# A change to a kernel

A Trainium2 kernel in Tile for eight cores. Each change is traced through the code before it is run; then its result is given, and at the end why.

## The inputs

From the reference program:

~~~python
kernel_name = 'mk_flamingo_gated_d1_seqx_r4_a3a7af'
~~~

The reference program's inputs, by name, type and shape, before any split over the cores:

~~~text
x: bfloat16 [16, 256, 256]
ctx_1024: bfloat16 [16, 256, 256]
g_xattn: bfloat16 [1]
g_ffn: bfloat16 [1]
L0_xattn_wq: bfloat16 [256, 256]
L0_xattn_wk: bfloat16 [256, 256]
L0_xattn_wv: bfloat16 [256, 256]
L0_ffn_Wg: bfloat16 [8, 256]
L0_ffn_W1: bfloat16 [8, 704, 256]
L0_ffn_W2: bfloat16 [8, 704, 256]
L0_ffn_W3: bfloat16 [8, 256, 704]
~~~

## The kernel

This version passes the check below.

~~~python
import concourse.bass as bass
from concourse import mybir
from concourse.dve_ops import TENSOR_MUL_SAT, TENSOR_SCALAR_MUL_SAT
from concourse.libnrt import ArmIdentity, fabric_of
F32 = mybir.dt.float32
BF = mybir.dt.bfloat16
FH = mybir.dt.float16
I32 = mybir.dt.int32
U32 = mybir.dt.uint32
AF = mybir.ActivationFunctionType
ALU = mybir.AluOpType
AX = mybir.AxisListType
ET = mybir.EngineType
GROUPS = [list(range(8))]
BIG = 3.0e38
def input_shard_spec():
    ax = ("core_a", "core_b", "hbm")
    return {
        "x": (ax, None, None),
        "ctx_1024": (ax, None, None),
        "L0_ffn_W1": (ax, None, None),
        "L0_ffn_W2": (ax, None, None),
        "L0_ffn_W3": (ax, None, None),
    }
def chip_arms():
    arms = {}
    for k in range(128):
        a = ArmIdentity(k, n=128)
        arms[a.logical] = a
    return arms
def kernel(tc, ins, outs):
    nc = tc.nc
    x_d, c_d = ins["x"], ins["ctx_1024"]
    w1_d, w2_d, w3_d = ins["L0_ffn_W1"], ins["L0_ffn_W2"], ins["L0_ffn_W3"]
    out_d = outs[0]
    V, A, G, T, SP = nc.vector, nc.scalar, nc.gpsimd, nc.tensor, nc.sync
    arms, fab = chip_arms(), fabric_of(None)
    def root_of(arm):
        t = arms[arm.logical - arm.logical % 8].pa
        return t, fab.reachable_engines(arm.pa.rid, arm.pa.se_id, t.rid, t.se_id)
    with tc.sbuf_pool(name="sb", bufs=1) as sb, tc.psum_pool(name="ps", bufs=1) as pp:
        def tl(name, shape, dt, **kw):
            return sb.tile(shape, dt, name=name, **kw)
        bank = [pp.tile([128, 512], F32, name=f"bank{i}") for i in range(8)]
        def bv(i, dt=F32):
            return bank[i][:] if dt == F32 else bank[i][:].bitcast(dt)
        cyc = [0, 1, 2, 3, 4, 5]
        def nxt():
            i = cyc.pop(0)
            cyc.append(i)
            return i
        with tc.manual_schedule(engines={ET.PE, ET.Activation, ET.DVE, ET.Pool}):
            wc = tl("wc", [128, 11, 256], BF, tag="r3")
            w3 = tl("w3", [128, 2, 704], BF, tag="r0")
            gx = tl("gx", [128, 2], BF)
            wg = tl("wg", [8, 256], BF)
            def warm(n, i=None):
                for _ in range(n):
                    T.matmul(bv(7)[:, 64:512] if i is None else bv(i), lhsT=zz[:, 0:128], rhs=zz[:, 0:448 if i is None else 512], start=True, stop=True)
            wqk = tl("wqk", [128, 3, 2, 256], BF, tag="r2")
            xb = tl("xb", [128, 2, 2, 256], BF)
            cb = tl("cb", [128, 2, 2, 256], BF)
            SP.dma_start(out=wc[:, 1:6, :], in_=w1_d[0, 0:640, :].rearrange("(p j) d -> p j d", j=5))
            A.dma_start(out=wc[0:64, 0, :], in_=w1_d[0, 640:704, :])
            SP.dma_start(out=wc[64:128, 0, :], in_=w2_d[0, 640:704, :])
            A.dma_start(out=wg[:], in_=ins["L0_ffn_Wg"][:, :])
            for i, nm in ((1, "L0_xattn_wk"), (0, "L0_xattn_wq")):
                (A, SP)[i].dma_start(out=wqk[:, i, :, :], in_=ins[nm][:, :].rearrange("(t p) h -> p t h", p=128))
            SP.dma_start(out=cb[:].rearrange("p b j d -> p b (j d)"), in_=c_d[:, :, :].rearrange("b (p j) d -> p b (j d)", j=2))
            A.dma_start(out=xb[:].rearrange("p b j d -> p b (j d)"), in_=x_d[:, :, :].rearrange("b (p j) d -> p b (j d)", j=2))
            A.dma_start(out=wc[:, 6:11, :], in_=w2_d[0, 0:640, :].rearrange("(p j) d -> p j d", j=5))
            A.dma_start(out=wqk[:, 2, :, :], in_=ins["L0_xattn_wv"][:, :].rearrange("(t p) h -> p t h", p=128))
            SP.dma_start(out=w3[:], in_=w3_d[0, :, :].rearrange("(t p) h -> p t h", p=128))
            cs, xs = [cb[:, b] for b in range(2)], [xb[:, b] for b in range(2)]
            idb = tl("idb", [128, 128], BF)
            idh = tl("idh", [128, 128], FH)
            ones = tl("ones", [128, 128], BF)
            tri = tl("tri", [128, 128], BF)
            io256 = tl("io256", [128, 256], BF)
            io512 = tl("io512", [128, 512], FH)
            io8 = tl("io8", [128, 8], F32)
            iof = tl("iof", [128, 512], F32, tag="q1")
            zz = tl("zz", [128, 512], BF)
            mh = tl("mh", [128, 4], F32)
            z8 = tl("z8", [128, 8], F32)
            ci = tl("ci", [128, 4], I32)
            wT = tl("wT", [128, 22, 128], BF)
            w3T = tl("w3T", [128, 6, 2, 128], BF)
            WT1 = tl("WT1", [128, 8, 1536], BF)
            WT2 = tl("WT2", [128, 8, 1280], BF)
            W3 = tl("W3", [128, 8, 1536], BF)
            ev = tl("ev", [128, 8, 2, 2, 256], BF)
            V.memset(zz[:], 0.0)
            V.memset(mh[:], -0.5)
            V.memset(z8[:], 0.0)
            for i, v in enumerate((1, 2, 256, 768)):
                V.memset(ci[:, i:i + 1], v)
            G.memset(ones[:], 1.0)
            G.affine_select(out=idb[:], in_=ones[:], compare_op=ALU.is_equal, fill=0.0, base=0,
                            pattern=[[1, 128]], channel_multiplier=-1)
            G.memset(w3T[64:128, 5, :, :], 0.0)
            G.dma_start(out=gx[:, 0:1], in_=ins["g_xattn"][:].unsqueeze(0).broadcast_to([128, 1]))
            G.dma_start(out=gx[:, 1:2], in_=ins["g_ffn"][:].unsqueeze(0).broadcast_to([128, 1]))
            G.tensor_copy(out=idh[:], in_=idb[:])
            G.affine_select(out=tri[:], in_=ones[:], compare_op=ALU.is_ge, fill=0.0, base=0,
                            pattern=[[1, 128]], channel_multiplier=-1)
            for i in range(6):
                T.matmul(bv(i), lhsT=zz[:, 0:128], rhs=zz[:], start=True, stop=True)
            gs = tl("gs", [8, 1], F32)
            wgc = tl("wgc", [8, 256], F32)
            wgh = tl("wgh", [8, 2, 256], BF)
            wgT = tl("wgT", [128, 2, 2, 8], BF)
            V.tensor_reduce(out=gs[:], in_=wg[:], axis=AX.X, op=ALU.add)
            V.tensor_scalar(out=gs[:], in0=gs[:], scalar1=-1.0 / 256, scalar2=None, op0=ALU.mult)
            V.tensor_scalar(out=wgc[:], in0=wg[:], scalar1=gs[:], scalar2=None, op0=ALU.add)
            V.tensor_copy(out=wgh[:, 0, :], in_=wgc[:])
            V.tensor_tensor(out=wgh[:, 1, :], in0=wgc[:], in1=wgh[:, 0, :], op=ALU.subtract)
            th = tl("th", [128, 2], F32)
            A.activation(out=th[:], in_=gx[:], func=AF.Tanh)
            wcoll = tc.collective(replica_groups=GROUPS, shared_outs=[WT1[:], WT2[:], W3[:]], sems=3, stream="w")
            wcc = wcoll.__enter__()
            def w_tr(blocks, p):
                for i, (t, j) in enumerate(blocks):
                    T.transpose(p[:, i * 128:(i + 1) * 128], wc[:, j, t * 128:(t + 1) * 128], idb[:])
            def w_out(eng, o0, n, p):
                eng(out=wT[:, o0:o0 + n, :].rearrange("p j q -> p (j q)"), in_=p[:, 0:n * 128])
            w_tr([(0, 0), (1, 0)] + [(0, j) for j in range(1, 6)], bv(0, BF))
            w_out(V.tensor_copy, 0, 7, bv(0, BF))
            w_tr([(1, j) for j in range(1, 6)], bv(1, BF))
            w_out(V.tensor_copy, 7, 5, bv(1, BF))
            winc1 = wcc.remote_dma_broadcast_einops(
                WT1[:], wT[:, 0:12, :].rearrange("p j q -> p (j q)"), remote_sem=wcc.sems[0], repeat="R p f -> S p R f")
            G.memset(ev[:].rearrange("p a b c d -> p (a b c d)").bitcast(F32), 0.0)
            wqkT = tl("wqkT", [128, 3, 2, 256], BF, tag="r1")
            cx = [tl(f"cx{b}", [128, 2, 2, 2, 128], BF) for b in range(2)]
            def tr_qkv(i, p):
                for ht in range(2):
                    for dt in range(2):
                        T.transpose(p[:, ht * 256 + dt * 128: ht * 256 + dt * 128 + 128],
                                    wqk[:, i, dt, ht * 128:(ht + 1) * 128], idb[:])
            def tr_cx(b, p):
                for w, src in enumerate((cs[b], xs[b])):
                    for dt in range(2):
                        for j in range(2):
                            o = ((w * 2 + dt) * 2 + j) * 128
                            T.transpose(p[:, o:o + 128], src[:, j, dt * 128:(dt + 1) * 128], idb[:])
            def cx_out(b, w, p):
                A.copy(out=cx[b][:, w, :, :, :].rearrange("p t j q -> p (t j q)"), in_=p[:, w * 512:w * 512 + 512])
            for i in (1, 0):
                tr_qkv(i, bv(2, BF)[:, i * 512:(i + 1) * 512])
            V.tensor_copy(out=wqkT[:, 0:2, :, :].rearrange("p i a b -> p (i a b)"), in_=bv(2, BF))
            warm(1, 6)
            for hl in range(2):
                for dt in range(2):
                    T.transpose(bv(6, BF)[:, (hl * 2 + dt) * 8:(hl * 2 + dt) * 8 + 8], wgh[:, hl, dt * 128:(dt + 1) * 128], idb[0:8, 0:8])
            V.tensor_copy(out=wgT[:].rearrange("p a b c -> p (a b c)"), in_=bv(6, BF)[:, 0:32])
            tr_cx(0, bv(3, BF))
            cx_out(0, 0, bv(3, BF))
            cx_out(0, 1, bv(3, BF))
            warm(1, 7)
            pm = [bv(m)[:, 0:256] for m in (1, 2)]
            for m in range(2):
                for k in range(2):
                    T.matmul(pm[m], lhsT=wqkT[:, 1, k, m * 128:(m + 1) * 128], rhs=wqkT[:, 0, k, :], start=k == 0, stop=k == 1)
            w_tr([(0, j) for j in range(6, 11)], bv(0, BF))
            w_tr([(1, j) for j in range(6, 11)], bv(7, BF))
            tr_cx(1, bv(4, BF))
            tr_qkv(2, bv(5, BF)[:, 0:512])
            st = tl("st", [128, 4, 6], F32)
            mv = tl("mv", [128, 4, 2], F32)
            rs = tl("rs", [128, 4], F32)
            ms = tl("ms", [128, 2], F32)
            Mh = tl("Mh", [128, 2, 2, 256], BF, tag="q0")
            def x_stat(*qs):
                for q in qs:
                    V.bn_stats(out=st[:, q, :], in_=xs[q // 2][:, q % 2, :])
            def x_agg(b):
                for q in (b * 2, b * 2 + 1):
                    V.bn_aggr(out=mv[:, q, :], in_=st[:, q, :])
            def x_rs(b):
                r = rs[:, b * 2:b * 2 + 2]
                V.tensor_scalar(out=r, in0=mv[:, b * 2:b * 2 + 2, 1], scalar1=1e-5, scalar2=None, op0=ALU.add)
                G.tensor_tensor(out=r, in0=r, in1=mh[:, 0:2], op=ALU.pow)
            x_stat(0)
            for m in range(2):
                V.tensor_reduce(out=ms[:, m:m + 1], in_=pm[m], axis=AX.X, op=ALU.add)
            V.tensor_scalar(out=ms[:], in0=ms[:], scalar1=-1.0 / 256, scalar2=None, op0=ALU.mult)
            for m in range(2):
                A.activation(out=Mh[:, 0, m, :], in_=pm[m], func=AF.Identity, bias=ms[:, m:m + 1])
            w_out(V.tensor_copy, 12, 5, bv(0, BF))
            for m in range(2):
                V.scalar_tensor_tensor(out=Mh[:, 1, m, :], in0=pm[m], scalar=ms[:, m:m + 1],
                                       in1=Mh[:, 0, m, :], op0=ALU.add, op1=ALU.subtract)
            cx_out(1, 0, bv(4, BF))
            A.copy(out=wqkT[:, 2, :, :].rearrange("p a b -> p (a b)"), in_=bv(5, BF)[:, 0:512])
            w_out(V.tensor_copy, 17, 5, bv(7, BF))
            winc2 = wcc.remote_dma_broadcast_einops(
                WT2[:], wT[:, 12:22, :].rearrange("p j q -> p (j q)"), remote_sem=wcc.sems[1], repeat="R p f -> S p R f")
            x_stat(1)
            x_agg(0)
            x_rs(0)
            x_stat(2)
            GW = [tl(f"GW{b}", [128, 2, 2, 256], BF) for b in range(2)]
            vv = [tl(f"vv{b}", [128, 2, 256], FH) for b in range(2)]
            pGv = []
            for b in range(2):
                pG = bv((0, 5)[b])
                for m in range(2):
                    n = 0
                    for hl in range(2):
                        for k in range(2):
                            T.matmul(pG[:, m * 256:(m + 1) * 256], lhsT=Mh[:, hl, k, m * 128:(m + 1) * 128],
                                     rhs=cx[b][:, 0, k, :, :].rearrange("p j q -> p (j q)"), start=n == 0, stop=n == 3)
                            n += 1
                pGv.append(pG.rearrange("p (m d) -> p m d", m=2))
                A.copy(out=GW[b][:, 0, :, :], in_=pGv[b])
                if b == 0:
                    cx_out(1, 1, bv(4, BF))
            def gw_lo(b):
                V.tensor_tensor(out=GW[b][:, 1, :, :], in0=pGv[b], in1=GW[b][:, 0, :, :], op=ALU.subtract)
            gw_lo(0)
            Pt = [tl(f"P{b}", [128, 2, 256], FH) for b in range(2)]
            nb = [tl(f"nb{b}", [128, 2], F32) for b in range(2)]
            sm = [tl(f"sm{b}", [128, 2], F32) for b in range(2)]
            wu = tl("wu", [128, 2, 16], BF)
            vw = [tl(f"vw{b}", [128, 2, 2, 8], FH) for b in range(2)]
            def logits(b):
                pl = [bv(i)[:, 0:256] for i in ((1, 2), (5, 0))[b]]
                for hl in range(2):
                    for j in range(2):
                        for k in range(2):
                            T.matmul(pl[j], lhsT=cx[b][:, 1, k, j, :], rhs=GW[b][:, hl, k, :], start=hl + k == 0, stop=hl + k == 2)
                return pl
            def s_red(b, pl, j):
                V.tensor_reduce(out=nb[b][:, j:j + 1], in_=pl[j], axis=AX.X, op=ALU.max)
            def s_exp(b, pl, j):
                V.scalar_tensor_tensor(out=nb[b][:, j:j + 1], in0=nb[b][:, j:j + 1], scalar=-1.0,
                                       in1=rs[:, b * 2 + j:b * 2 + j + 1], op0=ALU.mult, op1=ALU.mult)
                A.activation(out=Pt[b][:, j, :], in_=pl[j], func=AF.Exp, bias=nb[b][:, j:j + 1],
                             scale=rs[:, b * 2 + j:b * 2 + j + 1], accum_out=sm[b][:, j:j + 1])
            def vw_evac(b):
                ps = bv(6 + b)
                V.tensor_copy(out=vw[b][:, 0, :, :].rearrange("p j e -> p (j e)"), in_=ps[:, 0:16])
                V.tensor_tensor(out=vw[b][:, 1, :, :].rearrange("p j e -> p (j e)"), in0=ps[:, 0:16],
                                in1=vw[b][:, 0, :, :].rearrange("p j e -> p (j e)"), op=ALU.subtract)
            pu = bv(6)[:, 128:144]
            for m in range(2):
                n = 0
                for k in range(2):
                    for hl in range(2):
                        T.matmul(pu[:, m * 8:m * 8 + 8], lhsT=wqkT[:, 2, k, m * 128:(m + 1) * 128], rhs=wgT[:, hl, k, :],
                                 start=n == 0, stop=n == 3)
                        n += 1
            V.tensor_copy(out=wu[:, 0, :], in_=pu)
            V.tensor_tensor(out=wu[:, 1, :], in0=pu, in1=wu[:, 0, :], op=ALU.subtract)
            x_stat(3)
            pl0 = logits(0)
            s_red(0, pl0, 0)
            x_agg(1)
            s_exp(0, pl0, 0)
            x_rs(1)
            G.iota(iof[:], pattern=[[1, 512]], base=1, channel_multiplier=0,
                   allow_small_or_imprecise_dtypes=True)
            G.tensor_scalar(out=io8[:], in0=iof[:, 0:8], scalar1=-1.0, scalar2=None, op0=ALU.add)
            G.tensor_copy(out=io256[:], in_=iof[:, 0:256])
            G.tensor_copy(out=io512[:], in_=iof[:])
            gw_lo(1)
            s_red(0, pl0, 1)
            s_exp(0, pl0, 1)
            pv = [bv(3 + b) for b in range(2)]
            for b in range(2):
                for j in range(2):
                    for k in range(2):
                        T.matmul(pv[b][:, j * 256:(j + 1) * 256], lhsT=cx[b][:, 0, k, j, :], rhs=wqk[:, 2, k, :], start=k == 0, stop=k == 1)
            def vv_out(b):
                A.copy(out=vv[b][:].rearrange("p j d -> p (j d)"), in_=pv[b])
            vv_out(0)
            for b in range(2):
                ps = bv(6 + b)
                for j in range(2):
                    n = 0
                    for k in range(2):
                        for hl in range(2):
                            T.matmul(ps[:, j * 8:j * 8 + 8], lhsT=cx[b][:, 0, k, j, :], rhs=wu[:, hl, k * 8:k * 8 + 8], start=n == 0, stop=n == 3)
                            n += 1
            pl1 = logits(1)
            w3p, w3q = bv(2, BF), bv(1, BF)[:, 512:1024]
            def w3_tr(js):
                for j in js:
                    for dt in range(2):
                        o = (j * 2 + dt) * 128
                        if j < 4:
                            T.transpose(w3p[:, o:o + 128], w3[:, dt, 0:640].rearrange("p (q j) -> p j q", j=5)[:, j, :], idb[:])
                        elif j == 4:
                            T.transpose(w3q[:, o - 1024:o - 896], w3[:, dt, 0:640].rearrange("p (q j) -> p j q", j=5)[:, j, :], idb[:])
                        else:
                            T.transpose(w3q[0:64, o - 1024:o - 896], w3[:, dt, 640:704], idb[:])
            def w3_out(a, n):
                if a < 4:
                    A.copy(out=w3T[:, a:a + n, :, :].rearrange("p j t q -> p (j t q)"), in_=w3p[:, a * 256:(a + n) * 256])
                else:
                    A.copy(out=w3T[:, 4, :, :].rearrange("p t q -> p (t q)"), in_=w3q[:, 0:256])
                    A.copy(out=w3T[0:64, 5, :, :].rearrange("p t q -> p (t q)"), in_=w3q[0:64, 256:512])
            def w3_send():
                wi = wcc.remote_dma_broadcast_einops(
                    W3[:], w3T[:].rearrange("p j t q -> p (j t q)"), remote_sem=wcc.sems[2], repeat="R p f -> S p R f")
                wcc.wait_inc(wcc.sems[0], winc1, acquire=[WT1[:]])
                wcc.wait_inc(wcc.sems[1], winc2, acquire=[WT2[:]])
                wcc.wait_inc(wcc.sems[2], wi, acquire=[W3[:]])
                wcoll.__exit__(None, None, None)
            PT = [tl(f"PT{b}", [128, 2, 2, 128], FH) for b in range(2)]
            x1 = [tl(f"x1_{b}", [128, 2, 256], F32) for b in range(2)]
            xtb = [tl(f"xtb{b}", [128, 2, 256], BF) for b in range(2)]
            S = [tl(f"S{b}", [128, 2, 8, 256], BF) for b in range(2)]
            rank = [tl(f"rank{b}", [128, 24], F32) for b in range(2)]
            oh = [tl(f"oh{b}", [128, 2, 2, 8], BF) for b in range(2)]
            wts = [tl(f"wts{b}", [128, 2, 2], F32) for b in range(2)]
            po_ = [None, None]
            mx8 = [tl(f"mx8{b}", [128, 2, 8], F32) for b in range(2)]
            ix8 = [tl(f"ix8{b}", [128, 2, 8], U32) for b in range(2)]
            msk = [tl(f"msk{b}", [128, 2, 8], BF) for b in range(2)]
            posm = [tl(f"posm{b}", [128, 2, 8], F32) for b in range(2)]
            st2 = [tl(f"st2{b}", [128, 2, 6], F32) for b in range(2)]
            mv2 = [tl(f"mv2{b}", [128, 2, 2], F32) for b in range(2)]
            rs2 = [tl(f"rs2{b}", [128, 2], F32) for b in range(2)]
            nbm = [tl(f"nbm{b}", [128, 2], F32) for b in range(2)]
            nbi = [tl(f"nbi{b}", [128, 2, 8], I32) for b in range(2)]
            bas = [tl(f"bas{b}", [128, 8], F32) for b in range(2)]
            def st_scale(b, j):
                V.reciprocal(out=sm[b][:, j:j + 1], in_=sm[b][:, j:j + 1])
                V.tensor_scalar(out=Pt[b][:, j, :], in0=Pt[b][:, j, :], scalar1=sm[b][:, j:j + 1], scalar2=th[:, 0:1],
                                op0=ALU.mult, op1=ALU.mult)
            pPT = bv(1, FH)[:, 0:512]
            def st_tr(b, j):
                for kt in range(2):
                    T.transpose(pPT[:, j * 256 + kt * 128:j * 256 + kt * 128 + 128], Pt[b][:, j, kt * 128:(kt + 1) * 128], idh[:])
            def st_pt(b, j, eng):
                eng(out=PT[b][:, j, :, :].rearrange("p a c -> p (a c)"), in_=pPT[:, j * 256:j * 256 + 256])
            def st_pv(b):
                po = bv((3, 5)[b]).rearrange("p (j d) -> p j d", j=2)
                po_[b] = po
                ps = bv(6 + b)
                for j in range(2):
                    o = ps[:, 16 + j * 8:24 + j * 8]
                    n = 0
                    for k in range(2):
                        for hl in range(2):
                            T.matmul(o, lhsT=cx[b][:, 1, k, j, :], rhs=wgT[:, hl, k, :], start=n == 0, stop=False)
                            n += 1
                    for kt in range(2):
                        for hl in range(2):
                            n += 1
                            T.matmul(o, lhsT=PT[b][:, j, kt, :], rhs=vw[b][:, hl, kt, :], start=False, stop=n == 8)
                for j in range(2):
                    T.matmul(po[:, j, :], lhsT=idb[:], rhs=xs[b][:, j, :], start=True, stop=False)
                    for kt in range(2):
                        T.matmul(po[:, j, :], lhsT=PT[b][:, j, kt, :], rhs=vv[b][:, kt, :], start=False, stop=kt == 1)
            def st_top(b):
                ps = bv(6 + b)
                for j in range(2):
                    V.max(out=mx8[b][:, j, :], in_=ps[:, 16 + j * 8:24 + j * 8])
                for j in range(2):
                    V.max_index(out=ix8[b][:, j, :], in_max=mx8[b][:, j, :], in_values=ps[:, 16 + j * 8:24 + j * 8])
            def st_oh(b):
                V.tensor_tensor(out=oh[b][:], in0=io8[:].unsqueeze(1).unsqueeze(1).broadcast_to([128, 2, 2, 8]),
                                in1=ix8[b][:, :, 0:2].unsqueeze(3).broadcast_to([128, 2, 2, 8]), op=ALU.is_equal)
                V.tensor_tensor(out=msk[b][:], in0=oh[b][:, :, 0, :], in1=oh[b][:, :, 1, :], op=ALU.add)
            def st_rank(b):
                ps = bv(6 + b)
                T.matmul(ps[:, 32:40], lhsT=tri[:], rhs=msk[b][:, 0, :], start=True, stop=True)
                T.matmul(ps[:, 40:48], lhsT=tri[:], rhs=msk[b][:, 1, :], start=True, stop=False)
                T.matmul(ps[:, 40:48], lhsT=ones[:], rhs=msk[b][:, 0, :], start=False, stop=True)
                for j in range(2):
                    T.matmul(ps[:, 48:56], lhsT=ones[:], rhs=msk[b][:, j, :], start=j == 0, stop=j == 1)
            def st_stat(b):
                for j in range(2):
                    V.bn_stats(out=st2[b][:, j, :], in_=po_[b][:, j, :])
            def st_agg(b):
                for j in range(2):
                    V.bn_aggr(out=mv2[b][:, j, :], in_=st2[b][:, j, :])
                V.tensor_scalar(out=rs2[b][:], in0=mv2[b][:, :, 1], scalar1=1e-5, scalar2=None, op0=ALU.add)
                G.tensor_tensor(out=rs2[b][:], in0=rs2[b][:], in1=mh[:, 0:2], op=ALU.pow)
            def st_pos(b):
                ps = bv(6 + b)
                V.tensor_tensor(out=posm[b][:], in0=ps[:, 32:48].rearrange("p (j e) -> p j e", j=2), in1=msk[b][:], op=ALU.mult)
                V.tensor_scalar(out=nbi[b][:, 0, :], in0=ps[:, 48:56], scalar1=1.0, scalar2=None, op0=ALU.max)
            def st_rcopy(b):
                A.copy(out=rank[b][:], in_=bv(6 + b)[:, 32:56])
            def st_nbm(b):
                V.scalar_tensor_tensor(out=nbm[b][:], in0=mv2[b][:, :, 0], scalar=-1.0, in1=rs2[b][:], op0=ALU.mult, op1=ALU.mult)
            def st_xtb(b, js=(0, 1)):
                for j in js:
                    A.activation(out=xtb[b][:, j, :], in_=po_[b][:, j, :], func=AF.Identity, bias=nbm[b][:, j:j + 1], scale=rs2[b][:, j:j + 1])
            def st_x1(b):
                A.copy(out=x1[b][:], in_=po_[b])
            def st_bas(b):
                cnt = rank[b][:, 16:24]
                V.tensor_tensor_scan(out=bas[b][:], data0=cnt, data1=z8[:], initial=0.0, op0=ALU.add, op1=ALU.add)
                V.tensor_tensor(out=bas[b][:], in0=bas[b][:], in1=cnt, op=ALU.subtract)
                V.tensor_copy(out=nbi[b][:, 1, :], in_=bas[b][:])
                V.scalar_tensor_tensor(out=wts[b][:], in0=mx8[b][:, :, 0:2], scalar=th[:, 1:2],
                                       in1=rs2[b][:].unsqueeze(2).broadcast_to([128, 2, 2]), op0=ALU.mult, op1=ALU.mult)
            def st_S(b, eng, es):
                for e in es:
                    for j in range(2):
                        eng.tensor_scalar(out=S[b][:, j, e, :], in0=io256[:], scalar1=posm[b][:, j, e:e + 1], scalar2=None, op0=ALU.is_equal)
            why = "a group has 256 tokens and 512 pairs"
            _, cr = nc.values_load_multi_w_load_instructions(
                ci[0:1, 0:4], engines=(ET.PE, ET.Activation, ET.DVE), min_val=1, max_val=768, skip_runtime_bounds_check_because=why)
            c1, c2, c256, c768 = cr
            def load_regs(b, row, engines, lo, hi):
                r = []
                for i in range(2):
                    _, q = nc.values_load_multi_w_load_instructions(
                        nbi[b][0:1, row, i * 4:i * 4 + 4], engines=engines, min_val=lo, max_val=hi, skip_runtime_bounds_check_because=why)
                    r += list(q)
                return r
            def set_shapes(b, en):
                n = load_regs(b, 0, (en.engine,), 1, 256)
                for i in (0, 4):
                    if en is T:
                        T.move_shape([T.shape_register(b * 8 + i + q) for q in range(4)],
                                     [[(c1, n[i + q]), (c1, c1), (c1, c1), (c1, c1)] for q in range(4)])
                    else:
                        en.move_shape([en.shape_register(b * 16 + i + q) for q in range(4)],
                                      [[(c1, n[i + q]), (c256, c2), (c1, c1), (c1, c1)] for q in range(4)])
                        en.move_shape([en.shape_register(b * 16 + 8 + i + q) for q in range(4)],
                                      [[(c1, n[i + q]), (c768, c2), (c1, c1), (c1, c1)] for q in range(4)])
            hp = [tl(f"h{e}", [128, 6, 3, 256], BF, tag=f"r{e}") for e in range(4)]
            hs = [hp[e // 3][:, :, e % 3, :] for e in range(12)]
            yT = [tl(f"yT{b}", [128, 2, 768], BF) for b in range(2)]
            Sw = [tl(f"Sw{b}", [128, 2, 2, 512], BF, tag="Sw") for b in range(2)]
            swT = [tl(f"swT{b}", [128, 4, 2, 128], BF, tag=f"q{b}") for b in range(2)]
            yv = [tl(f"yv{b}", [128, 4, 256], BF) for b in range(2)]
            pos = [tl(f"pos{b}", [128, 2, 2], F32) for b in range(2)]
            tmp = tl("tmp", [128, 2, 2, 8], F32)
            xgs = {}
            def gather(g, e, bk=None, full=False):
                Rn = T.shape_register(g * 8 + e)
                p = bv(nxt() if bk is None else bk).rearrange("p (t n) -> p t n", t=2)
                for dt in range(2):
                    for j in range(2):
                        T.matmul(p[:, dt, :].shape_from_register(Rn), lhsT=xtb[g][:, j, dt * 128:(dt + 1) * 128],
                                 rhs=S[g][:, j, e, :].shape_from_register(Rn), start=j == 0, stop=j == 1)
                xg = tl("xg", [128, 2, 256], BF, tag="xg", bufs=8)
                R = A.shape_register(g * 16 + e)
                if full:
                    A.copy(out=xg[:], in_=p)
                else:
                    A.activation(out=xg[:].shape_from_register(R), in_=p.shape_from_register(R), func=AF.Copy)
                xgs[g, e] = xg
            def ffn_m(g, e, up):
                Rn = T.shape_register(g * 8 + e)
                xg = xgs[g, e]
                h = hs[(g * 8 + e) % 12]
                for pr in range(3):
                    p = bv(nxt()).rearrange("p (q n) -> p q n", q=2)
                    for q in range(2):
                        i = pr * 2 + q
                        for k in range(2):
                            if i == 5:
                                lw = WT1[:, e, k * 128 + 64 * up:k * 128 + 64 * up + 128]
                            elif up:
                                lw = WT2[:, e, (k * 5 + i) * 128:(k * 5 + i + 1) * 128]
                            else:
                                lw = WT1[:, e, (2 + k * 5 + i) * 128:(3 + k * 5 + i) * 128]
                            T.matmul(p[:, q, :].shape_from_register(Rn), lhsT=lw, rhs=xg[:, k, :].shape_from_register(Rn), start=k == 0, stop=k == 1)
                    hv = h[:, pr * 2:pr * 2 + 2, 0:256]
                    if up:
                        R2 = V.shape_register(g * 16 + 8 + e)
                        V.custom_op(TENSOR_MUL_SAT, out=hv.shape_from_register(R2), in0=p.shape_from_register(V.shape_register(g * 16 + e)),
                                    in1=hv.shape_from_register(R2), s0=BIG, s1=-BIG)
                    else:
                        A.activation(out=hv.shape_from_register(A.shape_register(g * 16 + 8 + e)),
                                     in_=p.shape_from_register(A.shape_register(g * 16 + e)), func=AF.Silu)
            def gate(g, e):
                ffn_m(g, e, 0)
            def up(g, e):
                ffn_m(g, e, 1)
            ysem = tc.alloc_semaphore("ysem")
            def ffn_b(g, es, base):
                for e in es:
                    Rn = T.shape_register(g * 8 + e)
                    Wv = W3[:, e, :].rearrange("p (j t q) -> p j t q", t=2, q=128)
                    i = nxt()
                    p = bv(i).rearrange("p (t n) -> p t n", t=2)
                    for dt in range(2):
                        for blk in range(6):
                            T.matmul(p[:, dt, :].shape_from_register(Rn), lhsT=Wv[:, blk, dt, :],
                                     rhs=hs[(g * 8 + e) % 12][:, blk, 0:256].shape_from_register(Rn), start=blk == 0, stop=blk == 5)
                    with tc.tile_critical(name="y_out", done={(ysem, 1): [bank[i], yT[g]]}):
                        V.custom_op(TENSOR_SCALAR_MUL_SAT, out=yT[g][:, :, bass.ds(base[e], 256)].shape_from_register(V.shape_register(g * 16 + 8 + e)),
                                    in0=p.shape_from_register(V.shape_register(g * 16 + e)),
                                    s0=1.0, s1=1.0, imm2=BIG).then_inc(ysem, 1)
            def sw_pos(g):
                t = rank[g][:, 0:16].rearrange("p (j e) -> p j e", j=2)
                V.tensor_tensor(out=t, in0=t, in1=bas[g][:].unsqueeze(1).broadcast_to([128, 2, 8]), op=ALU.add)
                V.tensor_tensor(out=tmp[:], in0=t.unsqueeze(2).broadcast_to([128, 2, 2, 8]), in1=oh[g][:], op=ALU.mult)
                V.tensor_reduce(out=pos[g][:], in_=tmp[:], axis=AX.X, op=ALU.add)
            def sw_build(g, j):
                for k in range(2):
                    V.tensor_scalar(out=Sw[g][:, k, j, :], in0=io512[:], scalar1=pos[g][:, j, k:k + 1], scalar2=wts[g][:, j, k:k + 1],
                                    op0=ALU.is_equal, op1=ALU.mult)
            def sw_tr(g, engs):
                for hf in range(2):
                    p = bv(nxt())
                    for s in range(2):
                        for j in range(2):
                            c = (s * 2 + j) * 128
                            for k in range(2):
                                T.matmul(p[:, c:c + 128], lhsT=Sw[g][:, k, j, (hf * 2 + s) * 128:(hf * 2 + s + 1) * 128], rhs=idb[:],
                                         start=k == 0, stop=k == 1)
                    engs[hf](out=swT[g][:, hf * 2:hf * 2 + 2, :, :].rearrange("p a b c -> p (a b c)"), in_=p)
            def y_tr(g):
                for hf in range(2):
                    p = bv(nxt(), BF)[:, 0:512]
                    for s in range(2):
                        for dt in range(2):
                            T.transpose(p[:, (s * 2 + dt) * 128:(s * 2 + dt + 1) * 128],
                                        yT[g][:, dt, (hf * 2 + s) * 128:(hf * 2 + s + 1) * 128], idb[:])
                    (A.copy if hf == 0 else V.tensor_copy)(out=yv[g][:, hf * 2:hf * 2 + 2, :].rearrange("p a b -> p (a b)"), in_=p)
            def combine(g, j):
                po = bv(nxt())[:, 0:256]
                for s in range(4):
                    T.matmul(po, lhsT=swT[g][:, s, j, :], rhs=yv[g][:, s, :], start=s == 0, stop=s == 3)
                res = tl(f"res{g}_{j}", [128, 256], BF)
                V.tensor_tensor(out=res[:], in0=po, in1=x1[g][:, j, :], op=ALU.add)
                return res
            ov = out_d[:, :, :].rearrange("(r b) (p j) d -> b j p r d", b=2, j=2)
            def send(g, pieces):
                res = [combine(g, j) for j in range(2)]
                for arm in tc.SwitchCoreId([ET.Pool], n=128):
                    r = arm.logical % 8
                    t, m = root_of(arm)
                    for j, p0, p1, sem in pieces:
                        cc.remote_dma(ev[p0:p1, r, g, j, :], res[j][p0:p1, :], remote_sem=cc.sems[sem],
                                      pid=t.pnc, routing_id=t.rid, dma_engine_mask=m)
                    if r == 0:
                        tot = sum(bin(root_of(arms[arm.logical + q])[1]).count("1") for q in range(8))
                        for j, p0, p1, sem in pieces:
                            cc.wait_inc(cc.sems[sem], tot, acquire=[ev[p0:p1, :, g, j, :]])
                for j, p0, p1, sem in pieces:
                    SP.dma_start(out=ov[g, j][p0:p1], in_=ev[p0:p1, :, g, j, :])
            st_scale(0, 0)
            vw_evac(0)
            st_scale(0, 1)
            st_tr(0, 0)
            w3_tr(range(0, 4))
            st_tr(0, 1)
            w3_tr((4, 5))
            st_pt(0, 0, A.copy)
            vv_out(1)
            w3_out(0, 1)
            s_red(1, pl1, 0)
            st_pt(0, 1, V.tensor_copy)
            s_exp(1, pl1, 0)
            s_red(1, pl1, 1)
            vw_evac(1)
            s_exp(1, pl1, 1)
            dum = tl("dum", [128, 2], F32)
            A.activation(out=dum[:], in_=th[:], func=AF.Silu)
            st_pv(0)
            st_top(0)
            st_oh(0)
            st_scale(1, 0)
            st_rank(0)
            st_tr(1, 0)
            st_stat(0)
            st_agg(0)
            warm(2)
            st_pos(0)
            st_S(0, V, (0,))
            st_S(0, G, (6,))
            st_scale(1, 1)
            st_tr(1, 1)
            set_shapes(0, T)
            w3_out(1, 1)
            set_shapes(0, A)
            st_rcopy(0)
            st_nbm(0)
            st_xtb(0)
            st_S(0, V, (1,))
            for j in range(2):
                st_pt(1, j, V.tensor_copy)
            st_x1(0)
            warm(3)
            gather(0, 0, 0)
            gather(0, 1, 4)
            w3_out(2, 2)
            w3_out(4, 2)
            w3_send()
            st_pv(1)
            st_S(0, V, (2, 3))
            st_top(1)
            st_oh(1)
            st_stat(1)
            st_agg(1)
            cyc[:] = [6, 1, 2, 0, 4, 3]
            with tc.collective(replica_groups=GROUPS, shared_outs=[ev[:]], sems=6, stream="o") as cc:
                for e in range(8):
                    gate(0, e)
                    if e < 6:
                        gather(0, e + 2)
                    if e == 0:
                        st_rank(1)
                        st_pos(1)
                        st_S(0, V, (4, 5))
                        st_nbm(1)
                        st_S(0, V, (7,))
                        st_S(1, G, range(0, 8))
                    if e == 2:
                        st_rcopy(1)
                        set_shapes(1, T)
                        st_xtb(1, (0,))
                        st_bas(0)
                        set_shapes(0, V)
                        sw_pos(0)
                    if e == 3:
                        st_xtb(1, (1,))
                    if e == 5:
                        base = load_regs(0, 1, (ET.DVE,), 0, 512)
                    if e == 6:
                        set_shapes(1, A)
                cyc.append(7)
                up(0, 0)
                gather(1, 0)
                up(0, 1)
                st_x1(1)
                cyc.append(5)
                up(0, 2)
                gate(1, 0)
                set_shapes(1, V)
                up(0, 3)
                gather(1, 1)
                up(0, 4)
                gate(1, 1)
                up(0, 5)
                gather(1, 2)
                up(0, 6)
                gate(1, 2)
                up(0, 7)
                gather(1, 3)
                up(1, 0)
                gate(1, 3)
                up(1, 1)
                up(1, 2)
                up(1, 3)
                ffn_b(0, (0, 1), base)
                st_bas(1)
                gather(1, 4)
                ffn_b(0, (2, 3), base)
                gate(1, 4)
                gather(1, 5)
                ffn_b(0, (4, 5), base)
                gate(1, 5)
                ffn_b(0, (6, 7), base)
                sw_build(0, 0)
                sw_build(0, 1)
                up(1, 4)
                gather(1, 6)
                sw_tr(0, (A.copy, A.copy))
                y_tr(0)
                up(1, 5)
                gate(1, 6)
                gather(1, 7)
                sw_pos(1)
                up(1, 6)
                send(0, ((0, 0, 128, 0), (1, 0, 128, 1)))
                gate(1, 7)
                sw_build(1, 0)
                sw_build(1, 1)
                base = load_regs(1, 1, (ET.DVE,), 0, 512)
                up(1, 7)
                ffn_b(1, (0, 1, 2, 3), base)
                sw_tr(1, (A.copy, A.copy))
                ffn_b(1, (4, 5, 6, 7), base)
                warm(3, nxt())
                y_tr(1)
                warm(2, nxt())
                send(1, ((0, 0, 64, 2), (0, 64, 128, 3), (1, 0, 64, 4), (1, 64, 128, 5)))
~~~

## The check

Each version is built for the chip and then run in the instruction-level simulator with its race detector on. The run must end, and the outputs must be finite and agree with the reference within bounds. A version can fail by a data race, a semaphore race, a deadlock, NaN or inf, wrong values, a read of memory that it has not written, or a refusal by the build. The simulator fills memory that was never written with NaN and refuses most reads of bytes that still belong to an earlier tile. Tile gives a tile its slot at its first write; tiles of one tag take their slots in the order in which the code first writes them, while other ready work may be reordered; a deadlock over slots is found when the kernel is built.

## Change 1, to the kernel above

~~~diff
--- before.py
+++ after.py
@@ -61,14 +61,14 @@
             xb = tl("xb", [128, 2, 2, 256], BF)
             cb = tl("cb", [128, 2, 2, 256], BF)
             SP.dma_start(out=wc[:, 1:6, :], in_=w1_d[0, 0:640, :].rearrange("(p j) d -> p j d", j=5))
+            A.dma_start(out=wg[:], in_=ins["L0_ffn_Wg"][:, :])
             A.dma_start(out=wc[0:64, 0, :], in_=w1_d[0, 640:704, :])
-            SP.dma_start(out=wc[64:128, 0, :], in_=w2_d[0, 640:704, :])
-            A.dma_start(out=wg[:], in_=ins["L0_ffn_Wg"][:, :])
-            for i, nm in ((1, "L0_xattn_wk"), (0, "L0_xattn_wq")):
-                (A, SP)[i].dma_start(out=wqk[:, i, :, :], in_=ins[nm][:, :].rearrange("(t p) h -> p t h", p=128))
+            A.dma_start(out=wc[64:128, 0, :], in_=w2_d[0, 640:704, :])
+            for i, nm in ((0, "L0_xattn_wq"), (1, "L0_xattn_wk")):
+                (SP, A)[i].dma_start(out=wqk[:, i, :, :], in_=ins[nm][:, :].rearrange("(t p) h -> p t h", p=128))
             SP.dma_start(out=cb[:].rearrange("p b j d -> p b (j d)"), in_=c_d[:, :, :].rearrange("b (p j) d -> p b (j d)", j=2))
             A.dma_start(out=xb[:].rearrange("p b j d -> p b (j d)"), in_=x_d[:, :, :].rearrange("b (p j) d -> p b (j d)", j=2))
-            A.dma_start(out=wc[:, 6:11, :], in_=w2_d[0, 0:640, :].rearrange("(p j) d -> p j d", j=5))
+            SP.dma_start(out=wc[:, 6:11, :], in_=w2_d[0, 0:640, :].rearrange("(p j) d -> p j d", j=5))
             A.dma_start(out=wqk[:, 2, :, :], in_=ins["L0_xattn_wv"][:, :].rearrange("(t p) h -> p t h", p=128))
             SP.dma_start(out=w3[:], in_=w3_d[0, :, :].rearrange("(t p) h -> p t h", p=128))
             cs, xs = [cb[:, b] for b in range(2)], [xb[:, b] for b in range(2)]
@@ -107,14 +107,11 @@
             for i in range(6):
                 T.matmul(bv(i), lhsT=zz[:, 0:128], rhs=zz[:], start=True, stop=True)
             gs = tl("gs", [8, 1], F32)
-            wgc = tl("wgc", [8, 256], F32)
+            wgc = tl("wgc", [8, 256], BF)
             wgh = tl("wgh", [8, 2, 256], BF)
             wgT = tl("wgT", [128, 2, 2, 8], BF)
-            V.tensor_reduce(out=gs[:], in_=wg[:], axis=AX.X, op=ALU.add)
-            V.tensor_scalar(out=gs[:], in0=gs[:], scalar1=-1.0 / 256, scalar2=None, op0=ALU.mult)
-            V.tensor_scalar(out=wgc[:], in0=wg[:], scalar1=gs[:], scalar2=None, op0=ALU.add)
-            V.tensor_copy(out=wgh[:, 0, :], in_=wgc[:])
-            V.tensor_tensor(out=wgh[:, 1, :], in0=wgc[:], in1=wgh[:, 0, :], op=ALU.subtract)
+            A.activation(out=wgc[:], in_=wg[:], func=AF.Identity, scale=-1.0 / 256, accum_out=gs[:])
+            A.activation(out=wgh[:, 0, :], in_=wg[:], func=AF.Identity, bias=gs[:])
             th = tl("th", [128, 2], F32)
             A.activation(out=th[:], in_=gx[:], func=AF.Tanh)
             wcoll = tc.collective(replica_groups=GROUPS, shared_outs=[WT1[:], WT2[:], W3[:]], sems=3, stream="w")
@@ -150,13 +147,14 @@
                 tr_qkv(i, bv(2, BF)[:, i * 512:(i + 1) * 512])
             V.tensor_copy(out=wqkT[:, 0:2, :, :].rearrange("p i a b -> p (i a b)"), in_=bv(2, BF))
             warm(1, 6)
+            tr_cx(0, bv(3, BF))
+            cx_out(0, 0, bv(3, BF))
+            cx_out(0, 1, bv(3, BF))
+            V.scalar_tensor_tensor(out=wgh[:, 1, :], in0=wg[:], scalar=gs[:], in1=wgh[:, 0, :], op0=ALU.add, op1=ALU.subtract)
             for hl in range(2):
                 for dt in range(2):
                     T.transpose(bv(6, BF)[:, (hl * 2 + dt) * 8:(hl * 2 + dt) * 8 + 8], wgh[:, hl, dt * 128:(dt + 1) * 128], idb[0:8, 0:8])
             V.tensor_copy(out=wgT[:].rearrange("p a b c -> p (a b c)"), in_=bv(6, BF)[:, 0:32])
-            tr_cx(0, bv(3, BF))
-            cx_out(0, 0, bv(3, BF))
-            cx_out(0, 1, bv(3, BF))
             warm(1, 7)
             pm = [bv(m)[:, 0:256] for m in (1, 2)]
             for m in range(2):
@@ -284,7 +282,7 @@
                             T.matmul(ps[:, j * 8:j * 8 + 8], lhsT=cx[b][:, 0, k, j, :], rhs=wu[:, hl, k * 8:k * 8 + 8], start=n == 0, stop=n == 3)
                             n += 1
             pl1 = logits(1)
-            w3p, w3q = bv(2, BF), bv(1, BF)[:, 512:1024]
+            w3p, w3q = bv(4, BF), bv(1, BF)[:, 0:512]
             def w3_tr(js):
                 for j in js:
                     for dt in range(2):
@@ -330,12 +328,12 @@
                 V.reciprocal(out=sm[b][:, j:j + 1], in_=sm[b][:, j:j + 1])
                 V.tensor_scalar(out=Pt[b][:, j, :], in0=Pt[b][:, j, :], scalar1=sm[b][:, j:j + 1], scalar2=th[:, 0:1],
                                 op0=ALU.mult, op1=ALU.mult)
-            pPT = bv(1, FH)[:, 0:512]
+            pPT = [[bv(i, FH)[:, 0:256] for i in q] for q in ((1, 2), (2, 0))]
             def st_tr(b, j):
                 for kt in range(2):
-                    T.transpose(pPT[:, j * 256 + kt * 128:j * 256 + kt * 128 + 128], Pt[b][:, j, kt * 128:(kt + 1) * 128], idh[:])
+                    T.transpose(pPT[b][j][:, kt * 128:kt * 128 + 128], Pt[b][:, j, kt * 128:(kt + 1) * 128], idh[:])
             def st_pt(b, j, eng):
-                eng(out=PT[b][:, j, :, :].rearrange("p a c -> p (a c)"), in_=pPT[:, j * 256:j * 256 + 256])
+                eng(out=PT[b][:, j, :, :].rearrange("p a c -> p (a c)"), in_=pPT[b][j])
             def st_pv(b):
                 po = bv((3, 5)[b]).rearrange("p (j d) -> p j d", j=2)
                 po_[b] = po
@@ -543,65 +541,63 @@
                     SP.dma_start(out=ov[g, j][p0:p1], in_=ev[p0:p1, :, g, j, :])
             st_scale(0, 0)
             vw_evac(0)
-            st_scale(0, 1)
             st_tr(0, 0)
-            w3_tr(range(0, 4))
-            st_tr(0, 1)
-            w3_tr((4, 5))
             st_pt(0, 0, A.copy)
             vv_out(1)
-            w3_out(0, 1)
+            st_scale(0, 1)
+            st_tr(0, 1)
             s_red(1, pl1, 0)
             st_pt(0, 1, V.tensor_copy)
             s_exp(1, pl1, 0)
             s_red(1, pl1, 1)
+            s_exp(1, pl1, 1)
             vw_evac(1)
-            s_exp(1, pl1, 1)
             dum = tl("dum", [128, 2], F32)
             A.activation(out=dum[:], in_=th[:], func=AF.Silu)
             st_pv(0)
             st_top(0)
             st_oh(0)
-            st_scale(1, 0)
+            w3_tr(range(6))
             st_rank(0)
-            st_tr(1, 0)
             st_stat(0)
             st_agg(0)
             warm(2)
             st_pos(0)
             st_S(0, V, (0,))
             st_S(0, G, (6,))
-            st_scale(1, 1)
-            st_tr(1, 1)
             set_shapes(0, T)
-            w3_out(1, 1)
+            w3_out(0, 2)
             set_shapes(0, A)
             st_rcopy(0)
             st_nbm(0)
             st_xtb(0)
+            st_scale(1, 0)
+            st_scale(1, 1)
             st_S(0, V, (1,))
+            warm(2)
             for j in range(2):
+                st_tr(1, j)
                 st_pt(1, j, V.tensor_copy)
             st_x1(0)
-            warm(3)
             gather(0, 0, 0)
-            gather(0, 1, 4)
+            gather(0, 1, 2)
             w3_out(2, 2)
             w3_out(4, 2)
             w3_send()
-            st_pv(1)
-            st_S(0, V, (2, 3))
-            st_top(1)
-            st_oh(1)
-            st_stat(1)
-            st_agg(1)
-            cyc[:] = [6, 1, 2, 0, 4, 3]
+            cyc[:] = [6, 3, 1, 0, 2, 4]
             with tc.collective(replica_groups=GROUPS, shared_outs=[ev[:]], sems=6, stream="o") as cc:
                 for e in range(8):
                     gate(0, e)
                     if e < 6:
                         gather(0, e + 2)
                     if e == 0:
+                        st_S(0, V, (2, 3))
+                        st_pv(1)
+                        st_top(1)
+                        st_oh(1)
+                        st_stat(1)
+                        st_agg(1)
+                    if e == 1:
                         st_rank(1)
                         st_pos(1)
                         st_S(0, V, (4, 5))
~~~

### Trace

1. Hunks in diff order.
   - Input DMAs: `wg`, `wc[64:128,0]`, `wq`/`wk` and `wc[:,6:11]` change queue or place; the destination bytes are unchanged.
   - Gate statistics: `gs`, `wgc` (now BF) and `wgh[:,0]` come from two ACT instructions.
   - `wgh[:,1]` and the four `wgT` transposes (bank 6) move below `tr_cx(0)`.
   - `w3p` moves from bank 2 to bank 4, and `w3q` from columns 512:1024 to 0:512 of bank 1.
   - `pPT` becomes banks (1,2) for b=0 and (2,0) for b=1.
   - The tail is reordered: `w3_tr`, `st_scale(1,*)`, `st_tr(1,*)`, `gather(0,1,2)`, and `cyc` is now [6,3,1,0,2,4].
   - `st_S(0, V, (2, 3))`, `st_pv(1)`, `st_top(1)`, `st_oh(1)`, `st_stat(1)` and `st_agg(1)` go from before the collective into `if e == 0`; the old e==0 work goes to `if e == 1`.

2. DMAs. Does every byte of `wc` still arrive? `wc[:,1:6]`, `wc[0:64,0]`, `wc[64:128,0]` and `wc[:,6:11]` are each loaded once. `(SP, A)[i]` with i=0 loads wq into `wqk[:,0]`, and i=1 loads wk into `wqk[:,1]`: the same contents. Readers depend on tiles, so the queue choice is only timing.

3. Gate statistics. The old code gave gs = -sum(wg)/256. The new `A.activation(out=wgc[:], in_=wg[:], func=AF.Identity, scale=-1.0 / 256, accum_out=gs[:])` sums the fp32 results of -wg/256 into the F32 `gs`; the Trainium skill's table page says the accumulator adds the fp32 results along the free dim. The value is the same up to rounding, and the BF `wgc` is read by nobody. `wgh[:,0]` = bf16(wg+gs). The later `V.scalar_tensor_tensor` gives (wg+gs)-wgh[:,0], the low part, with an [8,1] F32 scalar and SBUF operands all starting at partition 0. It is traced before the transposes that read `wgh[:,1]`. Legal and equivalent.

4. Bank 6 around the moved `wgT`: `warm(1, 6)` writes it, then the transposes write columns 0:32 and the copy reads them. The first later use, `pu`, is traced after. No open accumulation group stands there.

5. Banks 1, 2 and 4 in the tail. `pPT[0][0]` is bank 1, columns 0:256 FH, holding pl0[0] earlier; `s_exp(0, pl0, 0)` read it before. `st_pt(0, 0, A.copy)` drains it before `w3_tr(range(6))` puts `w3q` there: j=4 gives o-1024 = 0 and 128, and j=5 gives 256 and 384, so 0:512 fits. `pPT[0][1]` is bank 2 (pl0[1]), read by `s_exp(0,pl0,1)` already. Bank 4 held `pv[1]`; `vv_out(1)` now comes before `w3_tr`. Eight 128-column blocks of BF fill 1024 columns, that is 2 KiB. Each reuse is a tracked write after read.

6. For b=1: `st_tr(1,0)` uses bank 2, drained by `st_pt(0,1,...)`; `st_tr(1,1)` uses bank 0, where pl1[1] was read by `s_exp(1, pl1, 1)`. `gather(0, 0, 0)` and `gather(0, 1, 2)` come after both `st_pt(1, j, ...)`. `w3_out(0,2)`, `(2,2)` and `(4,2)` cover blocks 0 to 5 before `w3_send`.

7. Does the new `cyc` touch a live bank? `gate(0,0)` takes 6, 3, 1. Bank 6's ranks were read by `st_pos(0)` and `st_rcopy(0)`; bank 3 (po of b=0) by `st_xtb(0)`, `st_x1(0)` and `st_stat(0)`; bank 1's `w3q` by `w3_out(4,2)`. `gather(0,2)` takes 0, drained by `gather(0,0,0)`'s copy. `gate(0,1)` takes 2, 4, 6. Banks 5 and 7 serve `st_pv(1)` and stay outside until `cyc.append(7)` and `cyc.append(5)`. They hold.

8. Moved S builds. Who writes `S[0][:, j, e, :]` before each gather? `gather` reads `rhs=S[g][:, j, e, :].shape_from_register(Rn)`.
   - Before the loop, `S[0]` gets e=0 (`st_S(0, V, (0,))`), e=6 (`st_S(0, G, (6,))`) and e=1 (`st_S(0, V, (1,))`). `gather(0,0,0)` and `gather(0,1,2)` are covered.
   - Trip e=0: `gate(0, 0)`; then `if e < 6: gather(0, e + 2)` is `gather(0, 2)`; only after it comes `if e == 0: st_S(0, V, (2, 3))`.
   - So `gather(0,2)` reads `S[0][:, 0, 2, :]` and `S[0][:, 1, 2, :]`, which no earlier line has written.

9. Could the order be mended by scheduling? PE and DVE are under `manual_schedule`, and dependencies follow the traced order. At the gather there is no earlier writer of these bytes, so no read-after-write edge exists; the later `st_S` gets a write-after-read edge and must wait for the matmul. The read precedes the write on every schedule.

10. Could those bytes hold something usable? `S` is allocated under its own names "S0" and "S1", bufs=1, with no shared tag, and nothing else writes it. The memory is untouched, so it holds the NaN fill. The register count n is at least 1 (`max` with 1.0), so at least one column per j is read.

11. Remaining trips. e=1: `gather(0,3)` follows the e==0 build of 3. `gather(0,4)` at e=2 follows the e==1 build of (4,5). `gather(0,5)` at e=3 is covered, `gather(0,6)` has the Pool build, and `gather(0,7)` at e=5 follows `st_S(0,V,(7,))`. Only slice 2 is early.

12. Group 1: `st_rank(1)` at e=1 follows `st_oh(1)` at e=0, and `st_rcopy(1)` and `st_xtb(1)` come at e=2 after `st_agg(1)`. No cycle appears: `st_pv(1)` needs PT of b=1, written before the loop.

13. Weighing: banks, DMAs and statistics close. The one fault is certain: `gather(0, 2)` reads expert 2's selection matrix before `st_S(0, V, (2, 3))` writes it. The forecast is a read of never-written memory, met at that matmul; if the simulator lets it through, NaN would spread into `xg`, which is the same cause seen later.

Verdict before the run: it reads memory that it has not written, or goes out of bounds (chance of passing: 3 in 100).

### Result

The version read memory that it had not written, or went out of bounds.

~~~text
concourse.bass_interp.WorkerFailure: Worker process crashed during simulation: 6 (exit code 1), 7 (exit code 1)
Worker 6 raised RuntimeError: Attempt to read data for sbuf tensor S0_379 (id: 63) accessed memory that's uninitialized
(The other workers' errors are in this exception's `raised`, and on stderr.)
~~~

## Trying a fix

Step 8 found this fault. The message from worker 6 names `S0_379`, the tile `S[0]`, as uninitialized: `gather(0, 2)` reads slice 2 ahead of `st_S(0, V, (2, 3))`. That build has to be traced before the loop; slices 3 to 7 have their writers in time.

~~~diff
--- before.py
+++ after.py
@@ -585,4 +585,5 @@
             w3_out(4, 2)
             w3_send()
+            st_S(0, V, (2, 3))
             cyc[:] = [6, 3, 1, 0, 2, 4]
             with tc.collective(replica_groups=GROUPS, shared_outs=[ev[:]], sems=6, stream="o") as cc:
@@ -592,5 +593,4 @@
                         gather(0, e + 2)
                     if e == 0:
-                        st_S(0, V, (2, 3))
                         st_pv(1)
                         st_top(1)
~~~

The build of slices 2 and 3 now precedes `gather(0, 2)`, so the matmul gets a read-after-write edge. It needs only `io256` and `posm[0]`, both ready before the loop, so it adds no cycle and no space. `st_pv(1)` and its followers stay in the loop. The remaining risk is a fault hidden behind the first: the gate statistics, the changed banks or the rotation. Those close in a recount, so passing is likely. Chance of passing: 88 in 100.

The patched version passed the check.

The pass confirms that `gather(0, 2)` was the fault the check met, and that no second one lay behind it. The patch cures it; the patched version was not run on a chip. It gives up only the place of `st_S(0, V, (2, 3))` inside the loop. The same build under `e == 0` but above `if e < 6:` would also be traced in time. The other hunks passed together, none alone.

## Why change 1 failed

The rule comes from the check: most reads of memory that nothing has written are refused, this matmul's among them. Dependencies follow the traced order, so a writer traced below its reader can only be ordered after it. Before the change `st_S(0, V, (2, 3))` stood ahead of the collective, hence ahead of every gather of those slices.

The early read would stand on a chip too, though none was run: expert 2's tokens would be selected by whatever SBUF held.

The trace in hindsight. The forecast was right. Step 8 decided it by running trip e=0 and listing the writers of `S[0]`; steps 9 and 10 closed off rescue by scheduling or by another tile's data, and step 11 rightly left slice 2 as the one early read. Step 12 puts all of `st_xtb(1)` at e=2, but only `st_xtb(1, (0,))` is there: `st_xtb(1, (1,))` comes at e=3. Both still follow `st_agg(1)`, so its conclusion stands.

The patched version keeps the other places checked in steps 2 to 7, so its pass settles them together for the check: the DMA moves, the accumulated `gs`, the bank reuse and the new `cyc`.

To carry over. When a software-pipelined loop reads index e+2 in trip e, and a producer is moved into that loop, list the indices written before each trip's read, starting with the first; here the build sat below the read in the same trip.
